# Two-layer graph convolution, skip-period LSTMs, batch-normed feed-forward and row normalization

A Trainium2 kernel in raw Bass, and a series of changes to it. Each change is traced through the code, then its result is given.

The kernel works through the batch in halves of eight samples, and each half passes a front stage of graph mixing and linear layers, LSTM jobs for the full sequence and for skips of 2, 3 and 4, and a back stage that fills the resident buffer `z`. A planned order of operations per engine is cut into chunks; the repeating chunks run in a `Fori` loop on each engine and the others are unrolled. Counting semaphores, with the counts of the planned operations taken from `PER` and `AT`, order PE, ACT, DVE, Pool and the SP transfers. After the last half, ACT applies batch norm and ReLU to `z` in turns of eight chunks, Pool splits some chunks into float16 high and low parts, PE multiplies by the second-layer weights, and DVE takes statistics and keeps the products. A last phase scales these, adds the stored residual rows through PE, normalizes each row and stores the result.

## The inputs

The reference program's inputs, by name, type and shape:

~~~text
x: float32 [128, 128, 128]
adj: float32 [128, 128]
L0_gnn_Wg0: float32 [128, 128]
L0_gnn_bg0: float32 [128]
L0_gnn_Wg1: float32 [128, 128]
L0_gnn_bg1: float32 [128]
L0_gnn_Wih: float32 [4, 512, 128]
L0_gnn_Whh: float32 [4, 512, 128]
L0_gnn_bih: float32 [4, 512]
L0_gnn_bhh: float32 [4, 512]
L1_gnn_W1: float32 [256, 128]
L1_gnn_b1: float32 [256]
L1_gnn_g1: float32 [256]
L1_gnn_be1: float32 [256]
L1_gnn_W2: float32 [128, 256]
L1_gnn_b2: float32 [128]
L1_gnn_g2: float32 [128]
L1_gnn_be2: float32 [128]
~~~

## The kernel

This version passes the check below. Parts that the changes do not touch are left out, as marked.

~~~python
import math
from contextlib import ExitStack
import numpy as np
import concourse.bass as bass
from concourse import mybir
F32 = mybir.dt.float32
F16 = mybir.dt.float16
F32R = mybir.dt.float32r
ALU = mybir.AluOpType
ACT = mybir.ActivationFunctionType
P = 128
BANK = 512
EPS = 1e-5
GB = 8
SKIPS = (2, 3, 4)
W_SCALE = 2.0 ** 6
A_SCALE = 2.0 ** 4
H_SCALE = 2.0 ** 14
GATES_FIRST = ("i", "g", "o")
GATES_NEXT = ("i", "g", "f", "o")
GATE_AT = {"i": 0, "f": 1, "g": 2, "o": 3}
LSTM_JOBS = [("lstm", 1, c) for c in range(2)] + [("lstm", p, k) for p in SKIPS for k in range(p)]
def gates_of(job):
    return GATES_FIRST if job[1] == 1 or job[2] == 0 else GATES_NEXT
def columns_of(job):
    return BANK if job[1] == 1 else GB * (P // job[1])
def matmul_us(columns, passes):
    return passes * (columns / 2.4 + 2.5) / 1e3
ROUNDED_US = 0.235
MIX_US = 2 * matmul_us(2 * P + 7, 1)
WIDE_US = 2 * matmul_us(2 * BANK, 1)
def vector_us(columns, rate=1):
    return (77 + columns / rate) / 960 - 0.01
def scalar_us(columns, pointers):
    return (51 + 93 * pointers + columns / 1.2) / 1e3
FRONT_PAIRED = 3
BACK_WIDE = 2
LAST_APART = True
# ... lines 39 to 57 left out
BANK_OF = {"i": 0, "g": 1, "f": 2, "o": 0}
def bank_of(job, gate):
    return 2 if gate == "o" and gates_of(job) == GATES_FIRST else BANK_OF[gate]
def bank_reader(job, gate):
    return [n for n in gates_of(job) if bank_of(job, n) == BANK_OF[gate]][-1]
# ... lines 63 to 141 left out
def count_signals():
    total, at = {}, {}
    for _, op, _, _ in front_stage() + lstm_stage() + back_stage():
        name = signal_of(op)
        if name:
            total[name] = total.get(name, 0) + 1
            at[op] = total[name]
    return total, at
EARLIER = {
# ... lines 151 to 160 left out
SIGNAL_US = {"PE": {"ACT": 0.21, "DVE": 0.2, "PE": 4.0}, "ACT": {"PE": 0.29, "DVE": 0.16},
             "DVE": {"PE": 0.18, "DVE": 0.13, "ACT": 0.13, "POOL": 0.16}, "POOL": {"DVE": 0.2}}
AHEAD = {("DVE", "odd"): 0.1, ("DVE", "even"): 0.1, ("DVE", "front"): 0.3, ("DVE", "back"): -0.15,
         ("ACT", "back"): 0.4}
AHEAD_KIND = {("ACT", "mix0", "out"): 0.75, ("ACT", "lin0", "out"): -0.05, ("ACT", "lstm", 3): 0.05,
              ("ACT", "back", "z_stored"): -0.15, ("DVE", "back", "residual"): 0.1, ("DVE", "back", "stats"): 0.05}
AHEAD_LAST = {("back", 3): 0.15, ("front", 1): 0.1, ("back", 1): -0.2, ("front", 0): -0.05, ("odd", 0): -0.05}
AHEAD_OP = {
# ... lines 169 to 280 left out
def ahead(engine, stream, op, from_last):
    kind = op[0][0:2] if isinstance(op[0], tuple) else op[0:2]
    return (AHEAD_OP.get((engine, stream, op), 0) + AHEAD.get((engine, stream), 0) + AHEAD_KIND.get((engine, *kind), 0)
            + AHEAD_LAST.get((stream, from_last), 0))
# ... lines 285 to 319 left out
def cut_order(halves):
    order = plan_order(halves)
    cuts = [t for t, q, op in order["PE"] if op == ("mix0", "product", 0, 0) and q % 2 == 0]
    chunks = {e: [[(q - 2 * k, op) for t, q, op in ops
                   if (k == 0 or t >= cuts[k]) and (k + 1 == len(cuts) or t < cuts[k + 1])]
                  for k in range(len(cuts))] for e, ops in order.items()}
    runs = [(k0, k1) for k0 in range(1, len(cuts)) for k1 in range(k0 + 1, len(cuts))
            if all(c[k] == c[k0] for c in chunks.values() for k in range(k0, k1))
            and all(q + 2 * k0 >= by for c in chunks.values() for q, op in c[k0] for by, _ in EARLIER.get(op, ()))]
    return chunks, max(runs, key=lambda r: r[1] - r[0])
def gnn_lstm_kernel(nc, x, adj, adjT, w0, b0_rep, w1, b1_rep, wih1, b_ih, b_hh, wr, gw1, gw2, vec1, vec2, out):
    HALVES = x.shape[0]
    GROUPS = HALVES // 2
    HW = GB * P
    CHUNKS = HALVES * 2
    PER, AT = count_signals()
    CHUNK_OF, (LOOP_FROM, LOOP_TO) = cut_order(HALVES)
    x1_dram = nc.dram_tensor("x1_kept", [HALVES, P, HW], F32, kind="Internal").ap()
    with ExitStack() as ctx:
        def sb(name, shape, dt=F32):
            return ctx.enter_context(nc.sbuf_tensor(name, shape, dt))
        def sem(name):
            return ctx.enter_context(nc.semaphore(name))
# ... lines 343 to 372 left out
        def two(name, shape, dt=F32):
            return [sb(f"{name}{h}", shape, dt) for h in range(2)]
# ... lines 375 to 384 left out
        scaled = [mixed, h0T, x_front, rows_sb]
        shapes = (("bn", (GB, 6)), ("comb", (3, GB)), ("veps", (GB,)), ("rstd", (GB,)), ("mean_rstd", (GB,)))
        terms = {name: [sb(name, [P, *shape])[:]] for name, shape in shapes}
        for u in range(1, 4):
            at = 96 * (u - 1)
            for name, shape in shapes:
                size = math.prod(shape)
                t = acts["i"][0][:, at:at + size]
                terms[name].append(t.rearrange("p (a n) -> p a n", a=shape[0]) if len(shape) > 1 else t)
                at += size
        bn, comb, veps, rstd, mean_rstd = (terms[name] for name, _ in shapes)
        mv = sb("mv", [P, 2, 2])
        w_stage = z[:, 0:len(SKIPS), :, :]
        gw1_stage = z[:, len(SKIPS), 0, 0:2 * P].rearrange("p (j n) -> p j n", j=2)
        wih1_stage = z[:, len(SKIPS), 1, 0:3 * P].rearrange("p (j n) -> p j n", j=3)
        gate_bank = [[ctx.enter_context(nc.psum_tensor(f"gate_bank{h}{n}", [P, BANK], F32)) for n in range(3)]
                     for h in range(2)]
        front_bank = ctx.enter_context(nc.psum_tensor("front_bank", [P, BANK], F32))
        back_bank = ctx.enter_context(nc.psum_tensor("back_bank", [P, BANK], F32))
        setup_bank = gate_bank[1][2]
        row_bank = [gate_bank[0][0:2], gate_bank[1][0:2], [gate_bank[0][2], gate_bank[1][2]],
                    [front_bank, back_bank]]
        sem_adjT = sem("adjT_loaded")
        sem_first = sem("first_weights_loaded")
        sem_loaded = sem("weights_loaded")
# ... lines 410 to 425 left out
        S = {name: [sem(f"{name}{h}") for h in range(2)] if name in lstm_signals else sem(name) for name in PER}
# ... lines 427 to 462 left out
        def signal(ins, op, h):
            name = signal_of(op)
            ins.then_inc(S[name][h] if name in lstm_signals else S[name], 1)
        def wait(eng, op, g, h):
            name = signal_of(op)
            if name in lstm_signals:
                eng.wait_ge(S[name][h], g * PER[name] + AT[op])
            else:
                eng.wait_ge(S[name], g * (2 * PER[name]) + (h * PER[name] + AT[op]))
        def wait_earlier(eng, op, g, h, by):
            h_then = (h - by) % 2
            g_then = g + (h - by) // 2 if (h - by) // 2 else g
            if not (isinstance(g_then, int) and g_then < 0):
                wait(eng, op, g_then, h_then)
        def loads(g, h, extra=0):
            return g * 32 + (16 * h + 16 + extra)
        def run(eng, engine, emit):
            def chunk(k, at):
                for q, op in CHUNK_OF[engine][at]:
                    emit(op, k + q // 2 if q // 2 else k, q % 2)
            for k in range(LOOP_FROM):
                chunk(k, k)
            with eng.Fori(LOOP_FROM, LOOP_TO) as k:
                chunk(k, LOOP_FROM)
            for k in range(LOOP_TO, len(CHUNK_OF[engine])):
                chunk(k, k)
        def paired(g, h):
            return isinstance(g, int) and 2 * g + h < FRONT_PAIRED
        def wide(g, h):
            return isinstance(g, int) and 2 * g + h >= HALVES - BACK_WIDE
        def agg(n):
            both = rows[:, n, :].bitcast(F16)
            return both[:, 0:BANK], both[:, BANK:2 * BANK]
        def front_to(g, h, n):
            return back_bank if paired(g, h) and n == 1 else front_bank
        def back_to(g, h, n):
            return gate_bank[0][n - 1] if wide(g, h) and n else back_bank
        last_bank = [front_bank, *gate_bank[1]]
        last_mix_bank = last_bank[0:2]
        warm_bank = gate_bank[0][2]
        TURN = 8
        SPLIT = (5, 6, 7)
        RELU_ORDER = (0, 5, 1, 6, 2, 7, 3, 4)
        w2_hi, w2_lo = (acts["g"][0][:].bitcast(F16)[:, 2 * P * n:2 * P * (n + 1)].rearrange("p (j n) -> p j n", j=2)
                        for n in range(2))
        r_parts = [t[:].bitcast(F16) for t in (x_front, mixed, rows_sb)]
        z2_bank = [gate_bank[0][0], gate_bank[1][0], gate_bank[0][2], gate_bank[1][2]]
        LAST = HALVES // 4 - 1
        free_at_start = [z2_kept, y_full, y_norm]
        FIRST_LOADS, LOADS = 4, 8
        STAY_WARM = 20
        WARM_UP = 8
        block = ctx.enter_context(nc.Block())
        def scale_z2(eng, n, t, u):
            eng.wait_ge(y_full[u], 2 * t + 1)
            eng.tensor_scalar(scaled[u][:, n, :],
                              z[:, bass.ds(8 * t + (2 * u + n), 1), 0, :].rearrange("p o n -> p (o n)"),
                              small[:, 1:2], small[:, 2:3], ALU.mult, ALU.add).then_inc(y_scaled[n][u], 1)
        def flat(t):
            return t.rearrange("p a n -> p (a n)")
        def last_z_bank(n):
            return last_bank[(0, 2, 1, 3)[n]]
        def half_of(dram, g, h):
            if isinstance(g, int):
                return dram[2 * g + h]
            return dram[bass.ds(2 * g + h, 1)].rearrange("o p n -> p (o n)")
        def x1_at(g, h):
            return z[:, bass.ds(4 * g + 2 * h, 2), 1, :]
        @block.sync
        def _(sp):
            sp.dma_start(x_front[:, 0, :], x[0][:, 0:BANK]).then_inc(sem_x_first, 16)
            sp.dma_start(x_front[:, 1, :], x[0][:, BANK:2 * BANK]).then_inc(sem_x, 16)
            for dst, src in ((adj_sb[:], adj), (w0_sb[:], w0), (bias0[:], b0_rep),
                             (w1_sb[:], w1)):
                sp.dma_start(dst, src).then_inc(sem_first, 16)
            for dst, src in ((bias1[:], b1_rep), (lstm_bias[:], b_ih), (bhh_sb[:], b_hh), (wih1_stage, wih1),
                             (gw1_stage, gw1), (gw2_sb[:], gw2), (v1_sb[:], vec1), (v2_sb[:], vec2)):
                sp.dma_start(dst, src).then_inc(sem_loaded, 16)
            sp.dma_start(w_stage, wr).then_inc(sem_wr, 16)
            sp.dma_start(flat(rows[:]), x[0]).then_inc(sem_xb, 16)
            def next_front(g, h):
                wait(sp, ("mix0", "product", 1, 3), g, h)
                g_next, h_next = (g, 1) if h == 0 else (g + 1, 0)
                sp.dma_start(flat(x_front[:]), half_of(x, g_next, h_next)).then_inc(sem_x, 16)
            def back(g, h, more=True):
                wait(sp, ("back", "normed", 1), g, h)
                sp.dma_start(half_of(x1_dram, g, h), flat(normed[:])).then_inc(sem_kept, 16)
                if more:
                    wait(sp, ("back", "z", 3), g, h)
                    g_next, h_next = (g, 1) if h == 0 else (g + 1, 0)
                    sp.dma_start(flat(rows[:]), half_of(x, g_next, h_next)).then_inc(sem_xb, 16)
            for q in range(4):
                next_front(q // 2, q % 2)
# ... lines 556 to 563 left out
            for q in range(HALVES - 4, HALVES - 1):
                back(q // 2, q % 2, q + 2 < HALVES)
            sp.wait_ge(last_normed, 2)
            sp.dma_start(x1_dram[HALVES - 1], flat(normed[:])).then_inc(sem_kept, 16)
            sp.wait_ge(sem_kept, 16 * HALVES)
            def fetch_x1(g, h, signal):
                for c in range(2):
                    sp.wait_ge(z2_full[2 * h + c], g + 1)
                sp.dma_start(x1_at(g, h), half_of(x1_dram, g, h).rearrange("p (a n) -> p a n", a=2)
                             ).then_inc(signal, 16)
# ... lines 574 to 578 left out
            def store(t, u):
                g, h = 2 * t + u // 2, u % 2
                sp.wait_ge(y_norm[u], t + 2)
                sp.dma_start(half_of(out, g, h).rearrange("p (a n) -> p a n", a=2), x1_at(g, h)).then_inc(y_out, 16)
            with sp.Fori(0, LAST) as t:
                for u in range(4):
                    store(t, u)
            for u in range(2):
                store(LAST, u)
            sp.wait_ge(y_here, 1)
            store(LAST, 2)
            for n in range(2):
                if n == 0:
                    sp.wait_ge(y_last, 1)
                else:
                    sp.wait_ge(y_here, 2)
                sp.dma_start(out[HALVES - 1][:, n * BANK:(n + 1) * BANK], z[:, CHUNKS - 2 + n, 1, :]
                             ).then_inc(y_out, 16)
            sp.wait_ge(y_out, 16 * (HALVES + 1))
        @block.gpsimd
        def _(pool):
            for pair in free_at_start:
                for s in pair:
                    pool.sem_inc(s, 1)
            nc.gpsimd.memset(ident[:], 0.0).then_inc(sem_ident, 1)
            nc.gpsimd.memset(neg_half[:], -0.5).then_inc(sem_ident, 1)
            pool.wait_ge(sem_ident, 2)
            nc.gpsimd.affine_select(out=ident[:], in_=ident[:], compare_op=ALU.not_equal, fill=1.0, base=0,
                                    pattern=[[-1, P]], channel_multiplier=1).then_inc(sem_ident, 1)
            pool.wait_ge(sem_degree, 4)
            nc.gpsimd.tensor_tensor(small[:, 3:4], small[:, 2:3], neg_half[:, 0:1], ALU.pow).then_inc(sem_setup_pool, 1)
            def emit(op, g, h):
                wait(pool, ("back", "moments", 2), g, h)
                signal(nc.gpsimd.tensor_tensor(rstd[0][:], veps[0][:], neg_half[:], ALU.pow), op, h)
            run(pool, "POOL", emit)
            for n in range(2):
                at = slice(4 * n, 4 * n + 4)
                pool.wait_ge(last_moments, 4 * n + 4)
                nc.gpsimd.tensor_tensor(rstd[0][:, at], veps[0][:, at], neg_half[:, at], ALU.pow).then_inc(last_rstd, 1)
            pool.wait_ge(sem_bn1, 2)
            nc.gpsimd.tensor_tensor(small[:, 6:8], small[:, 4:6], neg_half[:, 0:2], ALU.pow).then_inc(sem_bn1_pow, 1)
            for c in range(CHUNKS // TURN):
                for k, m in enumerate(SPLIT):
                    pool.wait_ge(r_ready, c * (2 * TURN) + (2 * RELU_ORDER.index(m) + 2))
                    if c:
                        pool.wait_ge(z2_full[m % 4], (c - 1) * (TURN // 4) + (m // 4 + 1))
                    for j in range(2):
                        nc.gpsimd.tensor_copy(r_parts[k][:, j, 0:BANK], z[:, c * TURN + m, j, :]).then_inc(r_high, 1)
                    for j in range(2):
                        pool.wait_ge(r_high, c * (2 * len(SPLIT)) + (2 * k + j + 1))
                        nc.gpsimd.tensor_tensor(r_parts[k][:, j, BANK:2 * BANK], z[:, c * TURN + m, j, :],
                                                r_parts[k][:, j, 0:BANK], ALU.subtract).then_inc(r_split, 1)
            pool.wait_ge(sem_bn2, 2)
            nc.gpsimd.tensor_tensor(small[:, 13:14], small[:, 12:13], neg_half[:, 0:1], ALU.pow).then_inc(sem_bn2_pow, 1)
            pool.wait_ge(sem_bn2, 3)
            for u in range(4):
                scale_z2(pool, 1, 0, u)
            def row_powers(t, u, at=slice(0, GB), seen=0):
                first_twice = 1 if u == 0 and not seen and not (isinstance(t, int) and t == 0) else 0
                done = t + 1 + first_twice + seen
                pool.wait_ge(y_mom[u], 4 * done)
                nc.gpsimd.tensor_tensor(rstd[u][:, at], veps[u][:, at], neg_half[:, at], ALU.pow).then_inc(y_rstd[u], 1)
                pool.wait_ge(y_rstd[u], done)
                nc.gpsimd.tensor_tensor(mean_rstd[u][:, at], comb[u][:, 2, at], rstd[u][:, at], ALU.mult
                                        ).then_inc(y_shift[u], 1)
            for u in range(4):
                if u == 0:
                    row_powers(0, 0, slice(0, 4))
                    row_powers(0, 0, slice(4, 8), 1)
                else:
                    row_powers(0, u)
                scale_z2(pool, 1, 1, u)
            for t in range(1, LAST + 1):
                for u in range(4):
                    if t < LAST:
                        pool.wait_ge(y_mom[u], 4 * (t + 1 + (u == 0)))
                        scale_z2(pool, 1, t + 1, u)
                    row_powers(t, u)
        def window(t, p, k):
            nw = P // p
            return t[:, k:k + p * (nw - 1) + 1:p, :]
        def by_node(t):
            return t.rearrange("p (w b) -> p w b", b=GB)
        @block.tensor
        def _(pe):
            mm = nc.tensor.matmul
            def keep_warm(bank, count):
                for _ in range(count):
                    mm(bank[:], s_hi[0][:, 0:P], s_hi[0][:], start=True, stop=True)
            pe.wait_ge(sem_zeros, 1)
            keep_warm(gate_bank[0][0], WARM_UP)
            pe.wait_ge(sem_adjT, 16)
            def emit(op, g, h):
                if op == ("lin0", "product", 0, 0) and isinstance(g, int) and (g, h) == (0, 0):
                    pe.wait_ge(sem_first, 16 * FIRST_LOADS)
                    mm(setup_bank[:, 0:P], bias0[:], adjT_sb[:], start=True, stop=True).then_inc(sem_setup_pe, 1)
                if isinstance(op[0], tuple):
                    lstm_product(op, g, h)
# ... lines 677 to 680 left out
                if op == ("mix1", "product", 1, 3) and isinstance(g, int) and (g, h) == (0, 0):
                    pe.wait_ge(sem_setup, 2)
                    mm(setup_bank[:, 0:P], adj_sb[:], normed_sb[:, 1, P:2 * P], start=True, stop=True
                       ).then_inc(sem_setup_pe, 1)
            def front_product(op, g, h):
# ... lines 686 to 690 left out
                if stage == "mix0":
                    if isinstance(g, int) and (g, h) == (0, 0):
                        if i == 0:
                            pe.wait_ge(sem_x if n else sem_x_first, 16)
                    elif (n, i) == (0, 0):
                        pe.wait_ge(sem_x, loads(g, h))
                    if i == 0 and (n == 0 or not alone):
                        wait_earlier(pe, ("mix1", "low", 1 if alone else n), g, h, 1)
# ... lines 699 to 719 left out
            def back_product(op, g, h):
# ... lines 721 to 745 left out
                else:
# ... lines 747 to 750 left out
                    if isinstance(g, int) and (g, h) == (0, 0):
                        pe.wait_ge(sem_split, len(SKIPS) + 1)
                    high, low = agg(n // 2)
                    mm(bank[:], gw1_hi[:, n % 2, :], high, start=True, stop=False)
# ... lines 755 to 785 left out
                def high_part(dst, w, v, start):
                    mm(dst, w[0], v[0], start=start, stop=False)
                    mm(dst, w[1], v[0], start=False, stop=False)
# ... lines 789 to 825 left out
                    ins = mm(last_mix_bank[n][:, i * P:(i + 1) * P], normed[:, n, i * P:(i + 1) * P], ahatT[:],
                             start=True, stop=True)
                ins.then_inc(last_mix, 1)
            for n in range(4):
                if n % 2 == 0:
                    pe.wait_ge(last_low, n // 2 + 1)
                high, low = agg(n // 2)
                mm(last_z_bank(n)[:], gw1_hi[:, n % 2, :], high, start=True, stop=False)
                mm(last_z_bank(n)[:], gw1_lo[:, n % 2, :], high, start=False, stop=False)
                mm(last_z_bank(n)[:], gw1_hi[:, n % 2, :], low, start=False, stop=True).then_inc(last_z, 1)
            keep_warm(warm_bank, STAY_WARM)
            pe.wait_ge(w2_ready, 3)
            with pe.Fori(0, CHUNKS // TURN) as c:
                for m in range(TURN):
                    to = z2_bank[m % 4][:]
                    pe.wait_ge(z2_kept[m % 4], c * (TURN // 4) + (m // 4 + 1))
                    if m in SPLIT:
                        k = SPLIT.index(m)
                        pe.wait_ge(r_split, c * (2 * len(SPLIT)) + (2 * k + 2))
                        for j in range(2):
                            high, low = r_parts[k][:, j, 0:BANK], r_parts[k][:, j, BANK:2 * BANK]
                            mm(to, w2_hi[:, j, :], high, start=(j == 0), stop=False)
                            mm(to, w2_lo[:, j, :], high, start=False, stop=False)
                            last = mm(to, w2_hi[:, j, :], low, start=False, stop=(j == 1))
                    else:
                        for j in range(2):
                            pe.wait_ge(r_ready, c * (2 * TURN) + (2 * RELU_ORDER.index(m) + j + 1))
                            last = mm(to, gw2_sb[:, j, :],
                                      z[:, bass.ds(c * TURN + m, 1), j, :].rearrange("p o n -> p (o n)"),
                                      start=(j == 0), stop=(j == 1))
                    last.then_inc(z2_full[m % 4], 1)
            def x1_rows(t, u, n, first):
                return mm(row_bank[u][n][:], ident[:],
                          z[:, bass.ds(8 * t + (2 * u + n), 1), 1, :].rearrange("p o n -> p (o n)"),
                          start=first, stop=not first, skip_group_check=True)
            def rows_out(t, u, x1_there=()):
                pe.wait_ge(y_norm[u], t + 1)
                for n in range(2):
                    to = row_bank[u][n]
                    pe.wait_ge(y_scaled[n][u], t + 1)
                    for b in range(4):
                        at = slice(b * P, (b + 1) * P)
                        if n in x1_there:
                            last = mm(to[:, at], scaled[u][:, n, at], ident[:], start=False, stop=(b == 3),
# ... lines 870 to 873 left out
                    if n not in x1_there:
                        last = x1_rows(t, u, n, False)
                    last.then_inc(y_full[u], 1)
            pe.wait_ge(x1_back, 16 * (HALVES - 2))
            for u in range(2):
                pe.wait_ge(z2_kept[u], CHUNKS // 4 + 1)
            for u, n in ((0, 0), (0, 1), (1, 0)):
                x1_rows(0, u, n, True)
            for m in range(2, 4):
                pe.wait_ge(z2_kept[m], CHUNKS // 4 + 1)
            for u in range(4):
                rows_out(0, u, ((0, 1), (0,), (), ())[u])
# ... lines 886 to 890 left out
        def _(act):
            activation = nc.scalar.activation
            act.dma_start(adjT_sb[:], adjT).then_inc(sem_adjT, 16)
            act.wait_ge(sem_zeros, 1)
            activation(small[:, 0:1], s_hi[0][:, 0:1], ACT.Sigmoid)
            def weights_high(s):
                activation(w_hi[:, s], w_stage[:, s], ACT.Copy, scale=W_SCALE).then_inc(sem_high, 1)
            def first_weights():
                act.wait_ge(sem_wr, 16)
                weights_high(0)
            def other_weights():
                weights_high(1)
                weights_high(2)
                activation(gw1_hi[:], gw1_stage, ACT.Copy, scale=W_SCALE).then_inc(sem_high, 1)
            first_pair = {(0, ("mix1", "out", 1)): first_weights, (1, ("lin0", "out", 1)): other_weights}
            def emit(op, g, h):
                emit_one(op, g, h)
                if isinstance(g, int) and g == 0 and (h, op) in first_pair:
                    first_pair[h, op]()
            def emit_one(op, g, h):
                if isinstance(op[0], tuple):
                    job, what = op[0:2]
                    n = columns_of(job)
                    if what == "act":
# ... lines 915 to 917 left out
                        if gate == "i" and job == LSTM_JOBS[0]:
                            act.wait_ge(sem_setup, 1)
                        if gate == "o" and job == LSTM_JOBS[0]:
                            wait_earlier(act, (LSTM_JOBS[-1], "hidden"), g, h, 2)
# ... lines 922 to 926 left out
                                         scale=1.0 if p == 1 else 1.0 / (W_SCALE * H_SCALE))
                    else:
                        wait(act, (job, "cell" if "f" in gates_of(job) else "new"), g, h)
                        ins = activation(acts["f"][h][:, 0:n], cell[h][:, 0:n], ACT.Tanh)
                elif op[0] == "back":
                    _, what, n = op
                    if what == "mixed":
                        wait(act, ("back", "mix", n, 3), g, h)
                        ins = activation(agg(n)[0], back_to(g, h, n)[:], ACT.Copy)
                    else:
                        wait(act, ("back", "z", n), g, h)
                        at = z[:, bass.ds(4 * g + (2 * h + n // 2), 1), n % 2, :].rearrange("p o n -> p (o n)")
                        ins = activation(at, back_to(g, h, n)[:], ACT.Identity, bias=v1_sb[:, 0, n % 2:n % 2 + 1],
                                         scale=1.0 / (W_SCALE * A_SCALE))
                else:
                    stage, _, n = op
                    if stage == "mix0":
                        wait(act, (stage, "product", n, 3), g, h)
                        ins = activation(mixed[:, n, :], front_to(g, h, n)[:], ACT.Copy)
                    elif stage == "lin0":
                        wait(act, (stage, "biased", n), g, h)
                        ins = activation(h0T[:, n, :], h0T[:, n, :], ACT.Relu)
                    else:
                        wait(act, (stage, "product", n, 3), g, h)
                        wait_earlier(act, (LSTM_JOBS[n], "gate", "o"), g, h, 1)
                        ins = activation(h1_hi[:, n, :].rearrange("p (t b) -> p t b", b=4),
                                         front_to(g, h, n)[:].rearrange("p (b t) -> p t b", b=4), ACT.Relu)
                signal(ins, op, h)
            run(act, "ACT", emit)
            for n in range(2):
                act.wait_ge(last_mix, n + 1)
                activation(agg(n)[0], last_mix_bank[n][:], ACT.Copy).then_inc(last_mixed, 1)
            for n in range(4):
                act.wait_ge(last_z_stats, n + 1)
                activation(z[:, CHUNKS - 2 + n // 2, n % 2, :], last_z_bank(n)[:], ACT.Identity,
                           bias=v1_sb[:, 0, n % 2:n % 2 + 1], scale=1.0 / (W_SCALE * A_SCALE)).then_inc(last_z_stored, 1)
            act.wait_ge(last_z_stored, 4)
            act.wait_ge(sem_loaded, 16 * LOADS)
            act.wait_ge(sem_bn1, 3)
            with act.Fori(0, CHUNKS // TURN) as c:
                for m in RELU_ORDER:
                    for j in range(2):
                        at = z[:, bass.ds(c * TURN + m, 1), j, :].rearrange("p o n -> p (o n)")
                        activation(at, at, ACT.Relu, bias=small[:, 10 + j:11 + j], scale=small[:, 8 + j:9 + j]
                                   ).then_inc(r_ready, 1)
            def normed_rows(t, u, sets=range(2)):
                for n in sets:
                    for b in range(4):
                        at = z[:, bass.ds(8 * t + (2 * u + n), 1), 1, b * P:(b + 1) * P]
                        ins = activation(at.rearrange("p o n -> p (o n)"), row_bank[u][n][:, b * P:(b + 1) * P],
                                         ACT.Identity, bias=mean_rstd[u][:, 4 * n + b:4 * n + b + 1],
                                         scale=rstd[u][:, 4 * n + b:4 * n + b + 1])
                return ins
            act.wait_ge(sem_bn2, 3)
            for t, u in ((0, 1), (0, 2), (0, 3), (1, 0)):
                act.wait_ge(y_full[u], 2 * t + 1)
                activation(scaled[u][:, 0, :], z[:, 8 * t + 2 * u, 0, :], ACT.Identity, bias=small[:, 2:3],
                           scale=small[:, 1:2]).then_inc(y_scaled[0][u], 1)
            for n in range(2):
                act.wait_ge(y_shift[0], n + 1)
                ins = normed_rows(0, 0, (n,))
            ins.then_inc(y_norm[0], 1)
            for u in range(1, 4):
                act.wait_ge(y_shift[u], 1)
                normed_rows(0, u).then_inc(y_norm[u], 1)
            with act.Fori(1, LAST) as t:
                for u in range(4):
                    act.wait_ge(y_shift[u], t + 1 + (u == 0))
                    normed_rows(t, u).then_inc(y_norm[u], 1)
            for u in range(4):
                act.wait_ge(y_shift[u], LAST + 1 + (u == 0))
                normed_rows(LAST, u, range(2) if u < 2 else range(1)).then_inc(y_last if u == 3 else y_norm[u], 1)
        @block.vector
        def _(dve):
            ve = nc.vector
            ve.memset(s_hi[0][:], 0.0).then_inc(sem_zeros, 1)
            dve.wait_ge(sem_adjT, 16)
            dve.wait_ge(sem_first, 16 * FIRST_LOADS)
            dve.wait_ge(sem_ident, 3)
            scratch = normed_sb
            ve.tensor_copy(ident16[:], ident[:])
            ve.tensor_tensor(scratch[:, 0, 0:P], adj_sb[:], ident[:], ALU.mult)
            ve.tensor_tensor(scratch[:, 0, P:2 * P], adj_sb[:], adjT_sb[:], ALU.add)
            ve.tensor_tensor(adj_sb[:], adj_sb[:], ident[:], ALU.add).then_inc(sem_degree, 1)
            dve.wait_ge(sem_degree, 1)
            ve.tensor_tensor(scratch[:, 1, 0:P], scratch[:, 0, P:2 * P], scratch[:, 0, 0:P], ALU.subtract
                             ).then_inc(sem_degree, 1)
            dve.wait_ge(sem_degree, 2)
            ve.reduce_sum(small[:, 1:2], scratch[:, 1, 0:P], mybir.AxisListType.X).then_inc(sem_degree, 1)
            dve.wait_ge(sem_degree, 3)
            ve.tensor_scalar_add(small[:, 2:3], small[:, 1:2], 1.0).then_inc(sem_degree, 1)
            dve.wait_ge(sem_setup_pe, 1)
            ve.tensor_copy(bias0[:], setup_bank[:, 0:P]).then_inc(sem_degree, 1)
            dve.wait_ge(sem_degree, 5)
            def over4(t):
                return t[:].unsqueeze(1).broadcast_to([P, 4, P])
            def split_input_weights():
                dve.wait_ge(sem_loaded, 16 * LOADS)
                ve.tensor_copy(wih1_hi[:], wih1_stage).then_inc(sem_wih, 1)
                dve.wait_ge(sem_wih, 1)
                ve.tensor_tensor(wih1_lo[:], wih1_stage, wih1_hi[:].bitcast(F32), ALU.subtract).then_inc(sem_wih, 1)
                ve.tensor_tensor(lstm_bias[:], lstm_bias[:], bhh_sb[:], ALU.add).then_inc(sem_setup, 1)
                dve.wait_ge(sem_setup_pool, 1)
                ve.tensor_scalar(normed_sb[:, 1, P:2 * P], ident[:], small[:, 3:4], None, ALU.mult).then_inc(sem_setup, 1)
            def split_weights(s):
                if s == 0:
                    dve.wait_ge(sem_wr, 16)
                dve.wait_ge(sem_high, s + 1)
                for m in range(2):
                    last = ve.scalar_tensor_tensor(out=w_lo[:, s, m, :], in0=w_stage[:, s, m, :], scalar=W_SCALE,
                                                   in1=w_hi[:, s, m, :], op0=ALU.mult, op1=ALU.subtract)
                last.then_inc(sem_split, 1)
            def prepare_back():
                dve.wait_ge(sem_high, 4)
                ve.scalar_tensor_tensor(out=gw1_lo[:], in0=gw1_stage, scalar=W_SCALE, in1=gw1_hi[:], op0=ALU.mult,
                                        op1=ALU.subtract).then_inc(sem_split, 1)
            def scale_ahat():
                dve.wait_ge(sem_setup_pe, 2)
                ve.tensor_scalar(ahatT[:], setup_bank[:, 0:P], small[:, 3:4], A_SCALE, ALU.mult, ALU.mult).then_inc(sem_ahat, 1)
            first_half = {
                ("lin0", "biased", 1): split_input_weights,
# ... lines 1048 to 1076 left out
            def row_stats(t, bn_t, n):
                for b in range(4):
                    last = ve.bn_stats(bn_t[:, 4 * n + b, :], t[:, b * P:(b + 1) * P])
                return last
# ... lines 1081 to 1093 left out
            def normalize(src, dst, comb_t, rstd_t, n):
                for b in range(4 * n, 4 * n + 4):
                    at = slice(b * P, (b + 1) * P)
                    last = ve.tensor_scalar(flat(dst[:])[:, at], flat(src[:])[:, at], comb_t[:, 2, b:b + 1],
                                            rstd_t[:, b:b + 1], ALU.subtract, ALU.mult)
                return last
# ... lines 1100 to 1168 left out
            def early_aggregate(j):
                ve.bn_aggr(mv[:, j, :], z_moments[:, j, 0:CHUNKS - 2, :].rearrange("p c s -> p (c s)")
                           ).then_inc(early_moments, 1)
            wait(dve, ("back", "z_stats", 3), GROUPS - 1, 0)
            dve.wait_ge(sem_x, 16 * HALVES)
            for n in range(2):
                at = slice(4 * n, 4 * n + 4)
                dve.wait_ge(last_tokens, n + 1)
                ve.scalar_tensor_tensor(out=rows[:, n, :], in0=last_mix_bank[n][:], scalar=1.0 / H_SCALE,
                                        in1=x_front[:, n, :], op0=ALU.mult, op1=ALU.add).then_inc(last_residual, 1)
                dve.wait_ge(last_residual, n + 1)
                row_stats(rows[:, n, :], bn[0], n).then_inc(last_moments, 1)
# ... lines 1181 to 1187 left out
            for n in range(2):
                early_aggregate(n)
                dve.wait_ge(last_mixed, n + 1)
                high, low = agg(n)
                ve.tensor_tensor(low, last_mix_bank[n][:], high, ALU.subtract).then_inc(last_low, 1)
            dve.wait_ge(early_moments, 2)
            ve.memset(z_moments[:, :, CHUNKS - 3, 3:4], BANK * (CHUNKS - 2.0))
# ... lines 1195 to 1197 left out
            for n in range(4):
                dve.wait_ge(last_z, n + 1)
                ve.bn_stats(z_moments[:, n % 2, CHUNKS - 2 + n // 2, :], last_z_bank(n)[:]).then_inc(last_z_stats, 1)
            dve.wait_ge(early_moments, 3)
            dve.wait_ge(last_z_stats, 4)
# ... lines 1203 to 1206 left out
            scale = 1.0 / (W_SCALE * A_SCALE)
            ve.tensor_scalar(small[:, 4:6], mv[:, 0:2, 1], scale ** 2, EPS, ALU.mult, ALU.add).then_inc(sem_bn1, 1)
            ve.scalar_tensor_tensor(out=small[:, 14:16], in0=mv[:, 0:2, 0], scalar=-scale, in1=v1_sb[:, 0, :],
                                    op0=ALU.mult, op1=ALU.subtract).then_inc(bn1_mean, 1)
            dve.wait_ge(bn1_mean, 1)
            ve.tensor_tensor(small[:, 12:14], small[:, 14:16], v1_sb[:, 1, :], ALU.mult).then_inc(bn1_mean, 1)
            dve.wait_ge(bn1_mean, 2)
            dve.wait_ge(sem_bn1_pow, 1)
# ... lines 1215 to 1219 left out
            last.then_inc(sem_bn1, 1)
            ve.tensor_scalar(gw2_sb[:], gw2_sb[:], W_SCALE, None, ALU.mult).then_inc(w2_ready, 1)
            dve.wait_ge(w2_ready, 1)
            ve.tensor_copy(w2_hi, gw2_sb[:]).then_inc(w2_ready, 1)
            dve.wait_ge(w2_ready, 2)
            ve.tensor_tensor(w2_lo, gw2_sb[:], w2_hi, ALU.subtract).then_inc(w2_ready, 1)
            def z2_stats(c, m):
                dve.wait_ge(z2_full[m], c + 1)
                return ve.bn_stats(z_moments[:, 0, bass.ds(4 * c + m, 1), :].rearrange("p o s -> p (o s)"), z2_bank[m][:])
            def keep_z2(c, m):
                ve.tensor_scalar(z[:, bass.ds(4 * c + m, 1), 0, :].rearrange("p o n -> p (o n)"),
                                 z2_bank[m][:], 1.0 / W_SCALE, v2_sb[:, 0:1], ALU.mult, ALU.add).then_inc(z2_kept[m], 1)
            def z2_triples(c):
                return z_moments[:, 0, :, :].rearrange("p c s -> p (c s)")[:, max(6 * c - 3, 0):]
            def early_z2(c0, c1, turn):
                dve.wait_ge(z2_early, 3 * turn + 1)
                ve.bn_aggr(mv[:, 0, :], z2_triples(c0)[:, 0:6 * (c1 - c0) + (3 if c0 else 0)]).then_inc(z2_early, 1)
                dve.wait_ge(z2_early, 3 * turn + 2)
                ve.memset(z_moments[:, 0, c1 - 1, 3:4], float(BANK * c1))
                ve.tensor_copy(z_moments[:, 0, c1 - 1, 4:5], mv[:, 0, 0:1])
                ve.tensor_scalar(z_moments[:, 0, c1 - 1, 5:6], mv[:, 0, 1:2], float(BANK * c1), None, ALU.mult
                                 ).then_inc(z2_early, 1)
            QUARTERS = CHUNKS // 4
# ... lines 1243 to 1291 left out
            def row_terms(t, u, scaled_next, sets=range(2), seen=0):
                first_twice = 1 if u == 0 and not seen and not (isinstance(t, int) and t == 0) else 0
                at = slice(4 * sets[0], 4 * sets[-1] + 4)
                for n in sets:
                    dve.wait_ge(y_full[u], 2 * t + n + 2)
                    last = row_stats(row_bank[u][n], bn[u], n)
                last.then_inc(y_mom[u], 1)
                for step in range(3):
                    dve.wait_ge(y_mom[u], 4 * (t + first_twice + seen) + step + 1)
                    row_steps(bn[u][:, at, :], comb[u][:, :, at], veps[u][:, at], step).then_inc(y_mom[u], 1)
                    if step == 1 and scaled_next:
                        scale_z2(dve, 0, *scaled_next)
# ... lines 1304 to 1322 left out
INPUTS = ("x", "adj", "adjT", "w0", "b0_rep", "w1", "b1_rep", "wih1", "b_ih", "b_hh", "wr", "gw1", "gw2",
          "vec1", "vec2")
def kernel(**inputs):
# ... lines 1326 to 1350 left out
    for name in INPUTS:
        arrays[f"in_{name}"] = np.ascontiguousarray(laid[name])
        args.append(nc.dram_tensor(f"in_{name}", arrays[f"in_{name}"].shape, F32, kind="ExternalInput").ap())
    out = nc.dram_tensor("out", (nb // GB, P, GB * P), F32, kind="ExternalOutput").ap()
# ... lines 1355 to 1358 left out
~~~

## The check

Each version is built for the chip and then run in the instruction-level simulator with its race detector on. The run must end, and the outputs must be finite and agree with the reference within bounds. A version can fail by a data race (a PSUM bank conflict among them), a semaphore race, a deadlock, NaN or inf, wrong values, a read of memory that it has not written, or a refusal by the build. The simulator fills memory that was never written with NaN and refuses most reads of bytes that still belong to an earlier tile.

## Change 1, to the kernel above

~~~diff
--- before.py
+++ after.py
@@ -501,8 +501,13 @@
         last_mix_bank = last_bank[0:2]
         warm_bank = gate_bank[0][2]
         TURN = 8
-        SPLIT = (5, 6, 7)
-        RELU_ORDER = (0, 5, 1, 6, 2, 7, 3, 4)
+        FIRST_SPLIT, SPLIT = (7,), (2, 6, 7)
+        FIRST_RELUS, RELU_ORDER = (0, 1, 2, 3, 4, 7, 5, 6), (2, 0, 1, 6, 3, 4, 7, 5)
+        def split_parts(c, k, j):
+            return 2 * k + j + 1 if isinstance(c, int) and c == 0 else (
+                c * (2 * len(SPLIT)) + (2 * k + j + 1 - 2 * (len(SPLIT) - len(FIRST_SPLIT))))
+        def turn_order(c):
+            return (FIRST_SPLIT, FIRST_RELUS) if isinstance(c, int) and c == 0 else (SPLIT, RELU_ORDER)
         w2_hi, w2_lo = (acts["g"][0][:].bitcast(F16)[:, 2 * P * n:2 * P * (n + 1)].rearrange("p (j n) -> p j n", j=2)
                         for n in range(2))
         r_parts = [t[:].bitcast(F16) for t in (x_front, mixed, rows_sb)]
@@ -618,16 +623,18 @@
             pool.wait_ge(sem_bn1, 2)
             nc.gpsimd.tensor_tensor(small[:, 6:8], small[:, 4:6], neg_half[:, 0:2], ALU.pow).then_inc(sem_bn1_pow, 1)
             for c in range(CHUNKS // TURN):
-                for k, m in enumerate(SPLIT):
-                    pool.wait_ge(r_ready, c * (2 * TURN) + (2 * RELU_ORDER.index(m) + 2))
-                    if c:
+                split, relus = turn_order(c)
+                for k, m in enumerate(split):
+                    parts = r_parts[SPLIT.index(m)]
+                    pool.wait_ge(r_ready, c * (2 * TURN) + (2 * relus.index(m) + 2))
+                    if c > 1 or (c and m in FIRST_SPLIT):
                         pool.wait_ge(z2_full[m % 4], (c - 1) * (TURN // 4) + (m // 4 + 1))
                     for j in range(2):
-                        nc.gpsimd.tensor_copy(r_parts[k][:, j, 0:BANK], z[:, c * TURN + m, j, :]).then_inc(r_high, 1)
+                        nc.gpsimd.tensor_copy(parts[:, j, 0:BANK], z[:, c * TURN + m, j, :]).then_inc(r_high, 1)
                     for j in range(2):
-                        pool.wait_ge(r_high, c * (2 * len(SPLIT)) + (2 * k + j + 1))
-                        nc.gpsimd.tensor_tensor(r_parts[k][:, j, BANK:2 * BANK], z[:, c * TURN + m, j, :],
-                                                r_parts[k][:, j, 0:BANK], ALU.subtract).then_inc(r_split, 1)
+                        pool.wait_ge(r_high, split_parts(c, k, j))
+                        nc.gpsimd.tensor_tensor(parts[:, j, BANK:2 * BANK], z[:, c * TURN + m, j, :],
+                                                parts[:, j, 0:BANK], ALU.subtract).then_inc(r_split, 1)
             pool.wait_ge(sem_bn2, 2)
             nc.gpsimd.tensor_tensor(small[:, 13:14], small[:, 12:13], neg_half[:, 0:1], ALU.pow).then_inc(sem_bn2_pow, 1)
             pool.wait_ge(sem_bn2, 3)
@@ -835,15 +842,16 @@
                 mm(last_z_bank(n)[:], gw1_hi[:, n % 2, :], low, start=False, stop=True).then_inc(last_z, 1)
             keep_warm(warm_bank, STAY_WARM)
             pe.wait_ge(w2_ready, 3)
-            with pe.Fori(0, CHUNKS // TURN) as c:
+            def z2_turn(c):
+                split, relus = turn_order(c)
                 for m in range(TURN):
                     to = z2_bank[m % 4][:]
                     pe.wait_ge(z2_kept[m % 4], c * (TURN // 4) + (m // 4 + 1))
-                    if m in SPLIT:
-                        k = SPLIT.index(m)
-                        pe.wait_ge(r_split, c * (2 * len(SPLIT)) + (2 * k + 2))
+                    if m in split:
+                        parts = r_parts[SPLIT.index(m)]
+                        pe.wait_ge(r_split, split_parts(c, split.index(m), 1))
                         for j in range(2):
-                            high, low = r_parts[k][:, j, 0:BANK], r_parts[k][:, j, BANK:2 * BANK]
+                            high, low = parts[:, j, 0:BANK], parts[:, j, BANK:2 * BANK]
                             mm(to, w2_hi[:, j, :], high, start=(j == 0), stop=False)
                             mm(to, w2_lo[:, j, :], high, start=False, stop=False)
                             last = mm(to, w2_hi[:, j, :], low, start=False, stop=(j == 1))
@@ -854,6 +862,9 @@
                                       z[:, bass.ds(c * TURN + m, 1), j, :].rearrange("p o n -> p (o n)"),
                                       start=(j == 0), stop=(j == 1))
                     last.then_inc(z2_full[m % 4], 1)
+            z2_turn(0)
+            with pe.Fori(1, CHUNKS // TURN) as c:
+                z2_turn(c)
             def x1_rows(t, u, n, first):
                 return mm(row_bank[u][n][:], ident[:],
                           z[:, bass.ds(8 * t + (2 * u + n), 1), 1, :].rearrange("p o n -> p (o n)"),
@@ -963,12 +974,15 @@
             act.wait_ge(last_z_stored, 4)
             act.wait_ge(sem_loaded, 16 * LOADS)
             act.wait_ge(sem_bn1, 3)
-            with act.Fori(0, CHUNKS // TURN) as c:
-                for m in RELU_ORDER:
+            def relus(c):
+                for m in turn_order(c)[1]:
                     for j in range(2):
                         at = z[:, bass.ds(c * TURN + m, 1), j, :].rearrange("p o n -> p (o n)")
                         activation(at, at, ACT.Relu, bias=small[:, 10 + j:11 + j], scale=small[:, 8 + j:9 + j]
                                    ).then_inc(r_ready, 1)
+            relus(0)
+            with act.Fori(1, CHUNKS // TURN) as c:
+                relus(c)
             def normed_rows(t, u, sets=range(2)):
                 for n in sets:
                     for b in range(4):
~~~

It gives the first turn of the second-layer product its own split set and ReLU order, changes both for later turns, and peels that turn out of the PE and ACT loops. Two things are to be checked: whether the `r_ready` waits indexed by `RELU_ORDER` in `z2_turn` cover every ReLU the first turn reads, and whether `split_parts` gives the `r_high` and `r_split` counts reached in each turn.

In turn 0 `m` = 0 to 6 are unsplit. PE waits by `RELU_ORDER`, while ACT raises `r_ready` twice per entry of `FIRST_RELUS`. The `j` = 1 waits for `m` = 0 to 6 are 4, 6, 2, 10, 12, 16, 8; the ReLUs they read are done at 2, 4, 6, 8, 10, 14, 16. The wait at `m` = 2 is short, but PE passed 6 at `m` = 1; the wait at `m` = 6 is short, but PE passed 16 at `m` = 5. ACT's `relus(0)` waits on nothing from PE, so every count arrives. From turn 1 both sides use `RELU_ORDER`, 16 increments a turn.

Pool raises `r_high` and `r_split` twice in turn 0 and six times in each later turn. `split_parts` gives 1 and 2, then 3 to 8 in turn 1 and 9 to 14 in turn 2, and a `Fori` variable takes the later branch.

Chunk 7 uses `r_parts[2]` in both turns, and Pool's turn 1 waits for `z2_full[3]` at 2, the turn 0 product. Chunks 2 and 6 first fill their parts in turn 1.

Verdict: it passes the check.

Result: the version passed the check.

## Change 2, to the kernel above

~~~diff
--- before.py
+++ after.py
@@ -394,6 +394,7 @@
                 at += size
         bn, comb, veps, rstd, mean_rstd = (terms[name] for name, _ in shapes)
         mv = sb("mv", [P, 2, 2])
+        zsum = sb("zsum", [P, 8])
         w_stage = z[:, 0:len(SKIPS), :, :]
         gw1_stage = z[:, len(SKIPS), 0, 0:2 * P].rearrange("p (j n) -> p j n", j=2)
         wih1_stage = z[:, len(SKIPS), 1, 0:3 * P].rearrange("p (j n) -> p j n", j=3)
@@ -936,8 +937,10 @@
                     else:
                         wait(act, ("back", "z", n), g, h)
                         at = z[:, bass.ds(4 * g + (2 * h + n // 2), 1), n % 2, :].rearrange("p o n -> p (o n)")
-                        ins = activation(at, back_to(g, h, n)[:], ACT.Identity, bias=v1_sb[:, 0, n % 2:n % 2 + 1],
-                                         scale=1.0 / (W_SCALE * A_SCALE))
+                        activation(at, back_to(g, h, n)[:], ACT.Identity, bias=v1_sb[:, 0, n % 2:n % 2 + 1],
+                                         scale=1.0 / (W_SCALE * A_SCALE), accum_out=zsum[:, n:n+1])
+                        ins = activation(acts["f"][h][:, 0:BANK], back_to(g, h, n)[:], ACT.Square, bias=v1_sb[:, 0, n % 2:n % 2 + 1],
+                                         scale=1.0 / (W_SCALE * A_SCALE), accum_out=zsum[:, 4+n:4+n+1])
                 else:
                     stage, _, n = op
                     if stage == "mix0":
~~~

It adds a `zsum` buffer, gives the back-stage `z` activation an accumulator output, and follows it with a `Square` activation into `acts["f"][h]` that now carries the signal. Two things are to be checked: whether `acts["f"][h]` holds no live LSTM value whenever the `Square` writes it, and whether the signal on the second activation also covers the first one's write to `z`.

`acts["f"][h]` is the LSTM's buffer for gate `"f"`, and ACT also writes `ACT.Tanh` of `cell[h]` into it. One ACT queue carries the LSTM and back operations, and each half but the last, whose `z` has its own code, now adds four `Square` writes, `n` = 0 to 3, over 512 columns of that buffer. Their branch waits only for `("back", "z", n)`, a PE product. The diff gives the gate branch no wait for them; before it, this back activation wrote only `z`.

A forget gate's activation queued behind a `Square` of the same `h` waits for its own PE product, which says nothing of the `Square` having finished. The Trainium skill's page "ScalarE: Activation LUTs" says that back-to-back ACTIVATEs overlap, so queue order does not supply that either. With `h` = 0 both write `acts["f"][0]` and no semaphore stands between them: a data race.

The signal now sits on the `Square`, queued behind the Identity that writes `z`; both read the bank `back_to(g, h, n)`. The failure does not come from that place.

Verdict: it fails with a data race.

Result: the version failed with a data race.

~~~text
RaceCondition: Single-core race (core 0)
WRITE(gate_f0) without proper synchronization with prior op WRITE(gate_f0) which is Activation instruction #142, but this WRITE is only synchronized with Activation instructions through #140.
Prior Instruction I-4784 : ACT Activation out=[dt.float32@gate_f0_set:[[512, 128], [1, 512]], dt.float32@zsum_set+4:[[8, 128], [1, 1]]] in=[dt.float32@back_bank_set:[[512, 128], [1, 512]], dt.float32@v1_sb_set:[[6, 128], [1, 1]], 0.0009765625, 0] func=ActivationFunctionType.Square  update:S[z_stored]++1
Current Instruction I-4790 : ACT Activation wait:S[gates_full0]>=51 out=[dt.float32@gate_f0_set:[[512, 128], [1, 512]]] in=[dt.float32@gate_bank02_set:[[512, 128], [1, 512]], dt.float32@lstm_bias_set+5:[[16, 128], [1, 1]], 0.00000095367431640625, 0] func=ActivationFunctionType.Sigmoid  update:S[gate_ready0]++1
~~~

## Change 3, to the kernel above

~~~diff
--- before.py
+++ after.py
@@ -501,14 +501,19 @@
         last_mix_bank = last_bank[0:2]
         warm_bank = gate_bank[0][2]
         TURN = 8
-        SPLIT = (5, 6, 7)
-        RELU_ORDER = (0, 5, 1, 6, 2, 7, 3, 4)
+        FIRST_SPLIT, SPLIT = (7,), (2, 6, 7)
+        FIRST_RELUS, RELU_ORDER = (0, 1, 2, 3, 4, 7, 5, 6), (2, 0, 1, 6, 3, 4, 7, 5)
+        def split_parts(c, k, j):
+            return 2 * k + j + 1 if isinstance(c, int) and c == 0 else (
+                c * (2 * len(SPLIT)) + (2 * k + j + 1 - 2 * (len(SPLIT) - len(FIRST_SPLIT))))
+        def turn_order(c):
+            return (FIRST_SPLIT, FIRST_RELUS) if isinstance(c, int) and c == 0 else (SPLIT, RELU_ORDER)
         w2_hi, w2_lo = (acts["g"][0][:].bitcast(F16)[:, 2 * P * n:2 * P * (n + 1)].rearrange("p (j n) -> p j n", j=2)
                         for n in range(2))
         r_parts = [t[:].bitcast(F16) for t in (x_front, mixed, rows_sb)]
         z2_bank = [gate_bank[0][0], gate_bank[1][0], gate_bank[0][2], gate_bank[1][2]]
         LAST = HALVES // 4 - 1
-        free_at_start = [z2_kept, y_full, y_norm]
+        free_at_start = [z2_kept, y_norm]
         FIRST_LOADS, LOADS = 4, 8
         STAY_WARM = 20
         WARM_UP = 8
~~~

It changes `SPLIT` and `RELU_ORDER`, defines first-turn variants and two helper functions, and drops `y_full` from `free_at_start`. Two things are to be checked: whether the first `scale_z2` waits on `y_full` can be met before `rows_out` increments it, and whether the Pool, PE and ACT loops agree on `r_ready` and `r_split` counts under the new `SPLIT` and `RELU_ORDER`.

`scale_z2` begins with `eng.wait_ge(y_full[u], 2 * t + 1)`, which at `t` = 0 asks for 1. The increment that met it came from Pool's loop over `free_at_start`, and `y_full` has left that list, so each `y_full[u]` starts at 0. The other source is `rows_out` on PE. There `y_norm[0]` is at 1, but `n` = 0 next needs `y_scaled[0][0]` at 1 before its matmuls raise `y_full[0]`. The printed increments of `y_scaled` are in `scale_z2` and in ACT's loop, and both wait for `y_full[u]` first.

The circle closes: PE in `rows_out(0, 0, (0, 1))` waits for `y_scaled[0][0]`, whose writer waits for `y_full[0]`, which PE would raise. Pool stops at `scale_z2(pool, 1, 0, 0)` and ACT at `y_full[1]`. This is a deadlock.

Pool and PE read the one `SPLIT`, and Pool, PE and ACT the one `RELU_ORDER`, in every turn. Pool's `r_ready` waits in turn 0 are 2, 8 and 14, and `r_split` rises six per turn, as PE expects. That place holds; the new helpers go uncalled.

Verdict: it deadlocks.

Result: the version deadlocked.

~~~text
DeadlockException: Deadlock detected!
simulate(): machine quiescent with 73 timeline(s) still parked — deadlock:
  core 0 I-4298: parked on DeviceAcquire { device: Engine { engine: PE, component: WAIT_STAGE }, role: OTHER, parts: DeviceParts { mask: 65535, mode: 0 } }
  core 0 I-4298: parked on SemWait { wait: SyncWait { sync_type: semaphore, id: 171, ant_name: Some("y_scaled00"), wait_mode: sem_ge_imm, wait_value: Some(1), wait_reg: None }, receive_overhead_ns: 29 }
  core 0 I-4299: parked on DeviceAcquire { device: Engine { engine: PE, component: WAIT_STAGE }, role: OTHER, parts: DeviceParts { mask: 65535, mode: 0 } }
  core 0 I-4300: parked on DeviceAcquire { device: Engine { engine: PE, component: WAIT_STAGE }, role: OTHER, parts: DeviceParts { mask: 65535, mode: 0 } }
[cut]
~~~
